# A change to a kernel

A Trainium2 kernel in raw Bass. Each change is traced through the code before it is run; then its result is given, and at the end why.

## The inputs

From the reference program:

~~~python
kernel_name = 'mk_adj_resnorm_d4_adj_r2_53b48c'
~~~

The reference program's inputs, by name, type and shape:

~~~text
x: float32 [8, 1024, 128]
adj: int32 [1024, 1024]
L0_gnn_W: float32 [8, 128, 16]
L0_gnn_a_src: float32 [8, 16]
L0_gnn_a_dst: float32 [8, 16]
L0_gnn_beta_tilde: float32 []
L0_gnn_W_out: float32 [128, 128]
L1_gnn_W: float32 [128, 128]
L1_gnn_a: float32 [256, 1]
L2_gnn_Wq: float32 [128, 128]
L2_gnn_bq: float32 [128]
L2_gnn_Wk: float32 [128, 128]
L2_gnn_bk: float32 [128]
L2_gnn_Wv: float32 [128, 128]
L2_gnn_bv: float32 [128]
L2_gnn_Wo: float32 [128, 128]
L2_gnn_bo: float32 [128]
L2_gnn_gamma: float32 [128]
L2_gnn_beta: float32 [128]
L3_gnn_wq: float32 [128, 128]
L3_gnn_bq: float32 [128]
L3_gnn_wk: float32 [128, 128]
L3_gnn_bk: float32 [128]
L3_gnn_wv: float32 [128, 128]
L3_gnn_bv: float32 [128]
L3_gnn_wo: float32 [128, 128]
L3_gnn_bo: float32 [128]
~~~

## The kernel

This version passes the check below. Parts that the changes do not touch are left out, as marked.

~~~python
import math
from contextlib import ExitStack
import concourse.bass as bass
from concourse import mybir
F32 = mybir.dt.float32
F16 = mybir.dt.float16
BF16 = mybir.dt.bfloat16
I32 = mybir.dt.int32
ALU = mybir.AluOpType
ACT = mybir.ActivationFunctionType
AX = mybir.AxisListType
P = 128
LANES = 2
LAYERS = 4
PHASES = LANES * LAYERS
HALF = 512
EPS_LN = 1e-5
EPS_LOG = 1e-6
ABSENT = -1e30
HEADS = (8, 1, 4, 4)
SLOPE = (0.2, 0.01)
TAU_START = 80.0
CLIP = 10.0
HD = 32
SPLIT_ROWS = 3 * HD
RING = 8
LAG = (4, 0, 2, 2)
RHOS = 4
def phase_plan(NT):
    groups = {0: [4] * (2 * NT), 1: [1] * NT, 2: [2] * (2 * NT), 3: [2] * (2 * NT)}
    tile0, group0, group_of = [], [], []
    n_groups = 0
    for k in range(PHASES):
        tile0.append(len(group_of))
        group0.append(n_groups)
        for size in groups[k // LANES]:
            group_of += [n_groups] * size
            n_groups += 1
    return tile0, group0, group_of
# ... lines 40 to 52 left out
def stage_weight(name):
    if name.startswith("max"):
        return 1
    return {"out": 10, "k": 6, "v": 8}.get(name, 4)
def build(nc, x, adj, w0, a0s, a0d, beta0, wo0, w1, a1, w2, b2, gamma2, beta2, w3, b3, out):
    B, N, D = x.shape
    NT = N // P
    assert D == P and N == 2 * HALF and B % LANES == 0
    PAIRS = B // LANES
    tile0, group0, group_of = phase_plan(NT)
    QSCALE = float(HD) ** -0.5
    x_index = {}
# ... lines 65 to 67 left out
    def before(k, per_layer):
        return sum(per_layer[j // LANES] for j in range(k))
    def filled0(k):
        return before(k, (8 * NT, 0, 4 * NT, 4 * NT))
    def finished0(k):
        return before(k, (8 * NT, NT, 4 * NT, 0))
    def evac0(k):
        return before(k, (2, 2, 2 * NT, 2))
    def rho0(k):
        return before(k, (8, 1, 0, 0))
    def chunks0(k):
        return before(k, (0, 0, 2 * NT, 0))
    def added0(k):
        return before(k, (0, 0, 2 * NT - 2, 0))
    ctx = ExitStack()
    with ctx:
        def sb(name, shape, dt=F32):
            return ctx.enter_context(nc.sbuf_tensor(name, shape, dt))
        def ps(name, shape):
            return ctx.enter_context(nc.psum_tensor(name, shape, F32))
        all_sems = []
        def sem(name, looped=True):
            s = ctx.enter_context(nc.semaphore(name))
            if looped:
                all_sems.append(s)
            return s
        edge = sb("edge", [P, NT, N])
        absent = sb("absent", [P, NT, N], BF16)
        ring = sb("ring", [P, RING, N])
        rho = sb("rho", [P, RHOS, N])
        xn = [sb(f"xn{s}", [P, NT, P]) for s in range(LANES)]
        xT = [sb(f"xT{s}", [P, N]) for s in range(LANES)]
        U = [sb(f"U{s}", [P, 2, N]) for s in range(LANES)]
# ... lines 101 to 112 left out
        wsd = [sb(f"wsd{l}", [P, 2 * HEADS[l]]) for l in range(2)]
# ... lines 114 to 126 left out
        nkap = [sb(f"nkap{s}", [P, 8]) for s in range(LANES)]
        wj = [sb(f"wj{s}", [P, NT, 8]) for s in range(LANES)]
# ... lines 129 to 140 left out
        psS = ps("psS", [P, 2, N])
        psU = ps("psU", [P, 2, HALF])
# ... lines 143 to 151 left out
        s_xr = sem("psX_read")
# ... lines 153 to 155 left out
        s_nkap = sem("minus_kappa_ready")
        s_dm = sem("dst_minus_top_ready")
        s_wj = sem("w_and_g_ready")
# ... lines 159 to 170 left out
        s_rho_ps = sem("rho_in_psum")
        s_rho = sem("rho_ready")
        s_scores = sem("scores_ready")
        s_filled = sem("tile_filled")
        s_finished = sem("tile_finished")
        s_used = sem("tile_group_used")
        s_evac = sem("sums_out_of_psum")
# ... lines 178 to 213 left out
        WEIGHTS = [("q", 2), ("k", 2), ("v", 2), ("o", 2), ("q", 3), ("k", 3), ("v", 3), ("o", 3)]
        def lane_of(k):
            return k % LANES
        def due(t, tiles, k):
            weights = [stage_weight(name) for name in side_uses(k)]
            return sum(sum(weights[:i]) * tiles < t * sum(weights) for i in range(len(weights)))
        def due_reader(t, tiles, k):
            group, lag = ((4, LAG[0]), (1, LAG[1]), (2, LAG[2]), (2, LAG[3]))[k // LANES]
            return due(max(0, t // group * group - lag), tiles, k)
        def chunks_before_norm(k):
            uses, tiles = side_uses(k), 4 * NT
            n = next(n for n in range(tiles) if due_reader(n + 1, tiles, k) > uses.index("out"))
            return (n - 1) // 2 if n >= 3 else 0
        block = ctx.enter_context(nc.Block())
        @block.sync
        def _(sp):
# ... lines 230 to 250 left out
            with sp.Fori(0, PAIRS) as pair:
# ... lines 252 to 254 left out
                for k in range(2 * LANES, PHASES):
                    l, s = k // LANES, lane_of(k)
                    if l == 3:
                        sp.wait_ge(s_used, group0[k - LANES + 1])
                    for m, (dst, parts) in enumerate(((qs[s], (0, 0, 1)), (ks[s], (0, 1, 0)))):
                        sp.wait_ge(s_hi, 2 * (k - 4) + m + 1)
# ... lines 261 to 280 left out
        def _(pool):
# ... lines 282 to 293 left out
            with pool.Fori(0, PAIRS) as pair:
# ... lines 295 to 298 left out
                def rstds(count):
                    nonlocal norms
                    for _ in range(count):
                        norms += 1
                        pool.wait_ge(s_veps, norms)
                        nc.gpsimd.tensor_tensor(rstd[:, :], veps[:, :], mhalf[:, :], ALU.pow).then_inc(s_rstd, 1)
                for k in range(PHASES):
                    l, s = k // LANES, lane_of(k)
                    norms_in_side = 0 if k == 0 else 2 if (k - 1) // LANES == 2 else 1
                    if l == 2:
                        n_added = added0(k)
                        for n in range(2 * NT):
# ... lines 311 to 313 left out
                            if n % NT:
                                pool.wait_ge(s_scaled, chunks0(k) + n + 1)
                                if n_added:
                                    pool.wait_ge(s_added, n_added)
                                part = U[s][:, 0, half * HALF:(half + 1) * HALF]
                                nc.gpsimd.tensor_tensor(part, part, chunk[:, n % 2, :], ALU.add).then_inc(s_added, 1)
                                n_added += 1
                    else:
                        rstds(norms_in_side)
                rstds(1)
                pool.sem_inc(s_done["pool"], 1)
                pool.wait_ge(s_go, pair + 1)
        @block.scalar
        def _(act):
            link_n = [0]
            def link(ins):
                link_n[0] += 1
                ins.then_inc(s_achain, 1)
                act.wait_ge(s_achain, link_n[0])
            act.wait_ge(s_load, 16 * N_LOADS)
            act.wait_ge(s_b, 1)
            act.wait_ge(s_ones, 2)
            nc.scalar.activation(betac[:, 2:3], betac[:, 1:2], ACT.Exp).then_inc(s_aset, 1)
            act.wait_ge(s_aset, 1)
            nc.scalar.activation(betac[:, 3:4], betac[:, 2:3], ACT.Ln, bias=ones[:, 0:1]).then_inc(s_aset, 1)
            for t in range(NT):
                act.wait_ge(s_adjr, t + 1)
                nc.scalar.activation(edge[:, t, :], adj_eps[t], ACT.Ln).then_inc(s_ln, 1)
            act.wait_ge(s_b, 2)
            act.wait_ge(s_ln, NT)
            for t in range(NT):
                nc.scalar.activation(edge[:, t, :], edge[:, t, :], ACT.Exp, scale=betac[:, 1:2]).then_inc(s_pw, 1)
            act.wait_ge(s_setup, 1)
            def gat_rho(k, h):
                l, s = k // LANES, lane_of(k)
                act.wait_ge(s_rho_ps, rho0(k) + h + 1)
                if h >= RHOS:
                    act.wait_ge(s_filled, filled0(k) + RHOS * NT)
                elif k >= 1:
                    act.wait_ge(s_filled, filled0(k))
                    act.wait_ge(s_finished, finished0(k))
                nc.scalar.activation(rho[:, h % RHOS, :], psS[:, (h + l) % 2, :], ACT.Exp,
                                     bias=rbias[s][:, h:h + 1], scale=1.0 - SLOPE[l]).then_inc(s_rho, 1)
            def side(k):
                for name in side_uses(k):
                    m = x_index[k, name]
                    s = lane_of(k + 1)
                    l = (k + 1) // LANES
                    n_gat = k + 1
                    if name == "xT":
                        act.wait_ge(s_xw, m + 1)
                        nc.scalar.activation(xT[s][:, :], psX[:, :], ACT.Copy).then_inc(s_xr, 1)
                    elif name == "top_bc":
                        act.wait_ge(s_tau, n_gat + 1)
                        nc.scalar.activation(kap[s][:, 0:HEADS[l]], tau[:, 0:HEADS[l]], ACT.Exp, scale=-1.0)\
                            .then_inc(s_kap, 1)
                    elif name in ("values0", "values1"):
                        half = int(name[-1])
                        H = HEADS[l]
                        act.wait_ge(s_dm, 2 * n_gat + half + 1)
                        nc.scalar.activation(wj[s][:, 4 * half:4 * half + 4, 0:H], dm[:, :, 0:H], ACT.Exp,
                                             scale=1.0 - SLOPE[l])
                        nc.scalar.activation(gj[:, :, 0:H], dm[:, :, 0:H], ACT.Exp, scale=SLOPE[l]).then_inc(s_wj, 1)
                    elif name in ("q", "k"):
                        q = name == "q"
                        act.wait_ge(s_xw, m + 1)
                        i = 2 * (k + 1 - 4) + (not q)
                        if i >= 1:
                            act.wait_ge(s_lo, i)
                        if i >= 2:
                            j = i // 2 - 1
                            act.wait_ge(s_stack[2 + j // LANES, j % LANES], 24 * 16)
                        nc.scalar.activation(tmp[:, :, :].rearrange("p a b -> p (a b)"), psX[:, :], ACT.Identity,
                                             bias=bcol[l, name][:, :], scale=QSCALE if q else 1.0).then_inc(s_xr, 1)
                        act.wait_ge(s_xr, m + 1)
                        nc.scalar.activation(hilo[:, 1 - q, 0, :], tmp[:, :, :].rearrange("p a b -> p (a b)"),
                                             ACT.Copy).then_inc(s_hi, 1)
                    elif name == "max_rows":
                        act.wait_ge(s_xw, m + 1)
                        nc.scalar.activation(mrow[:, :], psX[0:32, 0:P], ACT.Copy, scale=-1.0).then_inc(s_mrow, 1)
                        act.wait_ge(s_mrow, k + 1 - 6 + 1)
                        act.sem_inc(s_xr, 1)
                    yield
            def free_slot(t):
                if t >= RING:
                    act.wait_ge(s_used, group_of[t - RING] + 1)
            with act.Fori(0, PAIRS) as pair:
                link_n[0] = 0
                for _ in side(-1):
                    pass
                for k in range(PHASES):
                    l, s = k // LANES, lane_of(k)
                    stages = side(k)
                    done = 0
                    tiles = {0: 8 * NT, 1: NT, 2: 4 * NT, 3: 4 * NT}[l]
                    def advance(t):
                        nonlocal done
                        while done < due_reader(t, tiles, k):
                            next(stages)
                            done += 1
                    if l == 0:
                        act.wait_ge(s_nkap, k + 1)
                        n = 0
                        for g in range(2):
                            if g == 0:
                                for h in range(4):
                                    gat_rho(k, h)
                            for jt in range(NT):
                                for h in range(4 * g, 4 * g + 4):
                                    t = tile0[k] + n
                                    free_slot(t)
                                    act.wait_ge(s_rho, rho0(k) + h + 1)
                                    nc.scalar.activation(ring[:, t % RING, :], rho[:, h % RHOS, :], ACT.Relu,
                                                         bias=nkap[s][:, h:h + 1], scale=wj[s][:, jt, h:h + 1])\
                                        .then_inc(s_filled, 1)
                                    n += 1
                                    advance(n)
                            if g == 0:
                                for h in range(4, 8):
                                    gat_rho(k, h)
                            act.wait_ge(s_used, group0[k] + NT * (g + 1))
                            nc.scalar.activation(U[s][:, g, :], psU[:, :, :].rearrange("p a b -> p (a b)"),
                                                 ACT.Copy).then_inc(s_evac, 1)
                    elif l == 1:
                        act.wait_ge(s_nkap, k + 1)
                        gat_rho(k, 0)
                        for n in range(NT):
                            advance(n + 1)
                        act.wait_ge(s_used, group0[k] + NT)
                        nc.scalar.activation(U[s][:, 0, :], psU[:, :, :].rearrange("p a b -> p (a b)"),
                                             ACT.Copy).then_inc(s_evac, 1)
                        nc.scalar.activation(U[s][:, 1, :], psS[:, 0, :], ACT.Copy).then_inc(s_evac, 1)
                    else:
                        def reciprocals(n):
                            i = chunks0(k) + n
                            act.wait_ge(s_den, i + 1)
                            if i >= 2:
                                act.wait_ge(s_rden, i - 1)
                            nc.scalar.activation(den_log[:, n % 2, :], psU[:, 1, :], ACT.Ln).then_inc(s_evac, 1)
                            act.wait_ge(s_evac, evac0(k) + n + 1)
                            if i >= 2:
                                act.wait_ge(s_scaled, i - 1)
                            nc.scalar.activation(rden[:, n % 2, :], den_log[:, n % 2, :], ACT.Exp, scale=-1.0).then_inc(s_rden, 1)
                        def evacuate(half):
                            act.wait_ge(s_used, group0[k] + NT * (half + 1))
                            nc.scalar.activation(U[s][:, :, half * HALF:(half + 1) * HALF], psU[:, :, :],
                                                 ACT.Copy).then_inc(s_evac, 1)
                        for n in range(2 * NT):
                            for p in range(2):
                                t = tile0[k] + 2 * n + p
                                act.wait_ge(s_scores, 4 * NT * (k - 4) + 2 * n + p + 1)
                                free_slot(t)
                                nc.scalar.activation(ring[:, t % RING, :], psS[:, p, :], ACT.Exp).then_inc(s_filled, 1)
                                if l == 2 and n >= 1 and p == 1:
                                    reciprocals(n - 1)
                                if l == 3 and n == NT and p == 1:
                                    evacuate(0)
                                advance(2 * n + p + 1)
                        if l == 2:
                            reciprocals(2 * NT - 1)
                        else:
                            evacuate(1)
                    for _ in stages:
                        pass
                for _ in side(PHASES):
                    pass
                act.sem_inc(s_done["act"], 1)
                act.wait_ge(s_go, pair + 1)
        @block.vector
        def _(dve):
            link_n = [0]
            chain = [s_vset]
            def link(ins):
                link_n[0] += 1
                ins.then_inc(chain[0], 1)
                dve.wait_ge(chain[0], link_n[0])
# ... lines 490 to 495 left out
            for l in range(2):
                H = HEADS[l]
                for side_ in range(2):
                    link(nc.vector.tensor_tensor(prod, wcat[l][:, 0:P], a_row[l][:, side_ * P:(side_ + 1) * P], ALU.mult))
                    link(nc.vector.tensor_reduce(wsd[l][:, side_ * H:(side_ + 1) * H],
                                                 prod.rearrange("p (h f) -> p h f", h=H), AX.X, ALU.add))
                link(nc.vector.tensor_copy(wcat[l][:, P:P + H], wsd[l][:, H:2 * H]))
            link(nc.vector.memset(rho[:, 0, 256:512], 0.0))
            nc.vector.tensor_copy(wpad[:, :, :, 0:16],
                                  raw["o", 0].rearrange("p (g q r) -> p g q r", g=2, q=4)).then_inc(s_wpad, 1)
# ... lines 506 to 515 left out
            for i, (n, l) in enumerate(WEIGHTS):
                dve.wait_ge(s_wT, i + 1)
                nc.vector.tensor_copy(wt[l, n][:, :], psX[:, (i % 2) * HALF:(i % 2) * HALF + P]).then_inc(s_wTr, 1)
            for g in range(2):
                i = len(WEIGHTS) + g
                dve.wait_ge(s_wT, i + 1)
                nc.vector.tensor_copy(woutp[:, g, :], psX[:, (i % 2) * HALF:(i % 2) * HALF + P]).then_inc(s_wTr, 1)
            for l in (2, 3):
                link(nc.vector.tensor_scalar(bcol[l, "q"][:, :], bcol[l, "q"][:, :], QSCALE, None, ALU.mult))
# ... lines 525 to 530 left out
            def gat_prologue(k, name, m):
                l, s = (k + 1) // LANES, lane_of(k + 1)
                n, H, lam = k + 1, HEADS[l], 1.0 - SLOPE[l]
                if name == "tops":
                    dve.wait_ge(s_xw, m + 1)
                    nc.vector.tensor_reduce(mx[0:2 * H, :], psX[0:2 * H, :], AX.X, ALU.max).then_inc(s_xr, 1)
                    dve.wait_ge(s_xr, m + 1)
                    nc.vector.tensor_scalar(diag[0:2 * H, 0:2 * H], identf[0:2 * H, 0:2 * H], mx[0:2 * H, :], None,
                                            ALU.mult).then_inc(s_diag, 1)
                elif name == "top_bc":
                    dve.wait_ge(s_xw, m + 1)
                    nc.vector.tensor_copy(tops[:, 0:2 * H], psX[:, 0:2 * H]).then_inc(s_xr, 1)
                    dve.wait_ge(s_xr, m + 1)
                    link(nc.vector.tensor_tensor(tau[:, 0:H], tops[:, 0:H], tops[:, H:2 * H], ALU.add))
                    link(nc.vector.tensor_scalar(tau[:, 0:H], tau[:, 0:H], lam, -TAU_START, ALU.mult, ALU.add))
# ... lines 546 to 548 left out
                    dve.wait_ge(s_kap, n + 1)
                    nc.vector.tensor_scalar(nkap[s][:, 0:H], kap[s][:, 0:H], -1.0, None, ALU.mult).then_inc(s_nkap, 1)
                else:
                    half = int(name[-1])
                    jts = slice(4 * half, 4 * half + 4)
                    dve.wait_ge(s_xw, m + 1)
                    if 2 * n + half >= 1:
                        dve.wait_ge(s_wj, 2 * n + half)
                    v = psX[:, :].rearrange("p (t c) -> p t c", c=2 * P)
                    nc.vector.tensor_tensor(dm[:, :, 0:H], v[:, :, P:P + H],
                                            tops[:, H:2 * H].unsqueeze(1).broadcast_to([P, 4, H]), ALU.subtract)\
                        .then_inc(s_dm, 1)
                    dve.wait_ge(s_wj, 2 * n + half + 1)
                    if l == 0:
                        if half == 0:
                            dve.wait_ge(s_zeroed, s + 1)
                        nc.vector.tensor_copy(vpad[s][:, jts, :, 16:17], gj[:, :, 0:H].unsqueeze(3)).then_inc(s_vals, 1)
                        nc.vector.tensor_tensor(vpad[s][:, jts, :, 0:16],
                                                v[:, :, 0:P].rearrange("p t (h f) -> p t h f", h=H),
                                                gj[:, :, 0:H].unsqueeze(3).broadcast_to([P, 4, H, 16]), ALU.mult)\
                            .then_inc(s_xr, 1)
                    else:
                        nc.vector.tensor_copy(gcol[s][:, jts, :], gj[:, :, 0:1].broadcast_to([P, 4, 32]))\
                            .then_inc(s_vals, 1)
                        nc.vector.tensor_tensor(vals[s][:, jts, :], v[:, :, 0:P],
                                                gj[:, :, 0:1].broadcast_to([P, 4, P]), ALU.mult).then_inc(s_xr, 1)
            norms = [0]
            def normalise(dst, src):
# ... lines 577 to 589 left out
            def epilogue(k, name, m):
# ... lines 591 to 593 left out
                def spread(col0, per):
                    nc.vector.tensor_copy(rexp[:, :, :].rearrange("p t (h r) -> p t h r", h=4),
                                          rn[:, 0:NT * per].rearrange("p (t h) -> p t h", h=per)[:, :, col0:col0 + 4]
                                          .unsqueeze(3).broadcast_to([P, NT, 4, 32])).then_inc(s_rexp, 1)
                if name == "den":
                    per = {0: 8, 1: 1, 2: 4, 3: 4}[l]
                    if l == 3:
                        nc.vector.tensor_scalar(rn[:, 0:NT * per], psX[:, 0:NT * per], 1e-37, None, ALU.max)\
                            .then_inc(s_xr, 1)
                        dve.wait_ge(s_xr, m + 1)
                        link(nc.vector.reciprocal(rn[:, 0:NT * per], rn[:, 0:NT * per]))
                    else:
                        nc.vector.reciprocal(rn[:, 0:NT * per], psX[:, 0:NT * per]).then_inc(s_xr, 1)
                        dve.wait_ge(s_xr, m + 1)
                    if l != 1:
                        spread(0, per)
                elif name in ("norm0", "norm1"):
                    g = int(name[-1])
                    nc.vector.tensor_tensor(U[s][:, g, :], U[s][:, g, :], psX[:, :], ALU.mult).then_inc(s_xr, 1)
                    if l == 0 and g == 0:
                        spread(4, 8)
                elif name == "out":
                    if l == 1:
                        nc.vector.scalar_tensor_tensor(tmp[:, :, :], ps3, 0.0,
                                                       rn[:, 0:NT].unsqueeze(2).broadcast_to([P, NT, P]),
                                                       ALU.max, ALU.mult).then_inc(s_xr, 1)
                        dve.wait_ge(s_xr, m + 1)
                        link(nc.vector.tensor_tensor(tmp[:, :, :], tmp[:, :, :], xn[s][:, :, :], ALU.add))
                    else:
                        nc.vector.tensor_tensor(tmp[:, :, :], ps3, xn[s][:, :, :], ALU.add).then_inc(s_xr, 1)
                        dve.wait_ge(s_xr, m + 1)
                    if l == 2:
                        link(normalise(tmp, tmp))
# ... lines 627 to 632 left out
            def side(k):
                n_epilogue = len(side_uses(k)) - (len(side_uses(-1)) if k == -1 else 0)
                names = side_uses(k)
                in_epilogue = k >= 1
                for name in names:
                    m = x_index[k, name]
                    if name == "xT":
                        in_epilogue = False
                    l, s = (k + 1) // LANES, lane_of(k + 1)
                    if in_epilogue:
                        epilogue(k, name, m)
                    elif name in ("tops", "top_bc", "values0", "values1"):
                        gat_prologue(k, name, m)
                    elif name in ("q", "k"):
                        q = name == "q"
                        i = 2 * (k + 1 - 4) + (not q)
                        dve.wait_ge(s_hi, i + 1)
                        if i >= 2:
                            j = i // 2 - 1
                            dve.wait_ge(s_stack[2 + j // LANES, j % LANES], 24 * 16)
                        nc.vector.tensor_tensor(hilo[:, 1 - q, 1, :], tmp[:, :, :].rearrange("p a b -> p (a b)"),
                                                hilo[:, 1 - q, 0, :], ALU.subtract).then_inc(s_lo, 1)
                    elif name == "v":
                        dve.wait_ge(s_xw, m + 1)
                        nc.vector.tensor_tensor(vals[s][:, :, :], psX[:, :].rearrange("p (t d) -> p t d", d=P),
                                                bvB[l][:, :].unsqueeze(1).broadcast_to([P, NT, P]), ALU.add)\
                            .then_inc(s_xr, 1)
                    elif name.startswith("max") and name != "max_rows":
                        i = int(name[3:])
                        dve.wait_ge(s_xw, m + 1)
                        nc.vector.tensor_reduce(mpart[:, i // 2, i % 2:i % 2 + 1],
                                                psX[:, (i % 2) * HALF:(i % 2 + 1) * HALF], AX.X, ALU.max)\
                            .then_inc(s_xr, 1)
                        if i == 63:
                            dve.wait_ge(s_xr, m + 1)
                            nc.vector.tensor_reduce(mcol[:, :], mpart[:, :, :], AX.X, ALU.max).then_inc(s_mcol, 1)
                    yield
            def normalise_chunk(k, n):
                s, half, i = lane_of(k), n // NT, chunks0(k) + n
                dve.wait_ge(s_used, group0[k] + n + 1)
                dve.wait_ge(s_rden, i + 1)
                if n >= 2:
                    dve.wait_ge(s_added, added0(k) + sum(1 for j in range(n - 1) if j % NT))
                elif k == 5:
                    dve.wait_ge(s_added, added0(k))
                dst = chunk[:, n % 2, :] if n % NT else U[s][:, 0, half * HALF:(half + 1) * HALF]
                nc.vector.tensor_tensor(dst, psU[:, 0, :], rden[:, n % 2, :], ALU.mult).then_inc(s_scaled, 1)
            with dve.Fori(0, PAIRS) as pair:
                link_n[0] = 0
# ... lines 682 to 684 left out
                for k in range(PHASES):
# ... lines 686 to 689 left out
                    for n in range(tiles):
                        t = tile0[k] + n
                        slot = ring[:, t % RING, :]
                        if l == 0:
                            g, jt, h = n // 32, n % 32 // 4, n // 32 * 4 + n % 4
                            dve.wait_ge(s_filled, filled0(k) + n + 1)
                            nc.vector.scalar_tensor_tensor(slot, slot, kap[s][:, h:h + 1], edge[:, jt, :],
                                                           ALU.add, ALU.mult).then_inc(s_finished, 1)
                        elif l == 1:
                            if n == 0:
                                dve.wait_ge(s_rho, rho0(k) + 1)
                            dve.wait_ge(s_used, group_of[t - RING] + 1)
                            link(nc.vector.tensor_scalar(slot, rho[:, 0, :], wj[s][:, n, 0:1], kap[s][:, 0:1],
                                                         ALU.mult, ALU.max))
                            nc.vector.scalar_tensor_tensor(slot, absent[:, n, :], 0.0, slot,
                                                           ALU.is_equal, ALU.mult).then_inc(s_finished, 1)
                        elif l == 2:
                            dve.wait_ge(s_filled, filled0(k) + n + 1)
                            nc.vector.tensor_scalar(slot, slot, math.exp(-CLIP), math.exp(CLIP), ALU.max, ALU.min)\
                                .then_inc(s_finished, 1)
                            if n % 2 and n >= 3:
                                normalise_chunk(k, n // 2 - 1)
# ... lines 712 to 723 left out
        def _(pe):
# ... lines 725 to 735 left out
            for i, (n, l) in enumerate(WEIGHTS):
                if i >= 2:
                    pe.wait_ge(s_wTr, i - 1)
                nc.tensor.transpose(psX[:, (i % 2) * HALF:(i % 2) * HALF + P], raw[n, l], identf[:, :]).then_inc(s_wT, 1)
            pe.wait_ge(s_wpad, 1)
            for g in range(2):
# ... lines 742 to 748 left out
            def side(k):
                in_epilogue = k >= 1
                for name in side_uses(k):
# ... lines 752 to 757 left out
                    if m - turns >= 1:
                        pe.wait_ge(s_xr, m - turns)
                    if name == "den":
                        pe.wait_ge(s_evac, evac0(j) + 2)
                        if l == 0:
                            for t in range(NT):
# ... lines 764 to 766 left out
                        elif l == 1:
                            for t in range(NT):
                                ins = mm(psX[:, t:t + 1], U[s][:, 1, t * P:(t + 1) * P], selD[:, :],
                                         start=True, stop=True)
                        else:
                            for t in range(NT):
                                ins = mm(psX[:, t * 4:t * 4 + 4], U[s][:, 1, t * P:(t + 1) * P],
                                         identf[:, 0:P:32], start=True, stop=True)
                    elif name in ("norm0", "norm1"):
                        n_before = before(j, (2, 0, 0, 1))
                        pe.wait_ge(s_rexp, n_before + int(name[-1]) + 1)
                        for t in range(NT):
                            ins = mm(psX[:, t * P:(t + 1) * P], rexp[:, t, :], identf[:, :], start=True, stop=True)
                    elif name == "out":
                        if l == 2:
                            pe.wait_ge(s_added, added0(j + 1))
                        for t in range(NT):
                            o = psX[:, t * P:(t + 1) * P]
                            if l == 0:
                                mm(o, U[s][:, 0, t * P:(t + 1) * P], woutp[:, 0, :], start=True, stop=False)
                                ins = mm(o, U[s][:, 1, t * P:(t + 1) * P], woutp[:, 1, :], start=False, stop=True)
                            elif l == 1:
                                ins = nc.tensor.transpose(o, U[s][:, 0, t * P:(t + 1) * P], identf[:, :])
                            else:
                                mm(o, U[s][:, 0, t * P:(t + 1) * P], wt[l, "o"][:, :], start=True, stop=False)
                                ins = mm(o, ones[0:1, :], bo[l][:, :], start=False, stop=True)
                    elif name == "xT":
                        if l == 0:
                            pe.wait_ge(s_x_in[s], 16)
                        else:
                            pe.wait_ge(s_xn, k)
                        for t in range(NT):
                            ins = nc.tensor.transpose(psX[:, t * P:(t + 1) * P], xn[s][:, t, :], identf[:, :])
                    elif name == "tops":
                        H = HEADS[l]
                        for i in range(2):
                            ins = mm(psX[0:2 * H, i * HALF:(i + 1) * HALF], wsd[l][:, :],
                                     xT[s][:, i * HALF:(i + 1) * HALF], start=True, stop=True)
                    elif name == "top_bc":
                        H = HEADS[l]
                        pe.wait_ge(s_diag, k + 2)
                        ins = mm(psX[:, 0:2 * H], ones[0:2 * H, :], diag[0:2 * H, 0:2 * H], start=True, stop=True)
                    elif name in ("values0", "values1"):
                        for i in range(4):
                            t = 4 * int(name[-1]) + i
                            ins = mm(psX[:, i * 2 * P:i * 2 * P + P + HEADS[l]], xT[s][:, t * P:(t + 1) * P],
                                     wcat[l][:, :], start=True, stop=True)
                    elif name in ("q", "k"):
                        for i in range(2):
                            ins = mm(psX[:, i * HALF:(i + 1) * HALF], wt[l, name][:, :],
                                     xT[s][:, i * HALF:(i + 1) * HALF], start=True, stop=True)
                    elif name == "v":
                        for t in range(NT):
                            ins = mm(psX[:, t * P:(t + 1) * P], xT[s][:, t * P:(t + 1) * P], wt[l, "v"][:, :],
                                     start=True, stop=True)
                    elif name == "max_rows":
                        pe.wait_ge(s_mcol, j - 6 + 1)
                        ins = nc.tensor.transpose(psX[0:32, 0:P], mcol[:, :], identf[:, :])
                    else:
                        i = int(name[3:])
                        if i == 0:
                            pe.wait_ge(s_stack[l, s], 24 * 16)
                        h, t, jh = i // 16, i % 16 // 2, i % 2
                        ins = mm(psX[:, jh * HALF:(jh + 1) * HALF], qs[s][0:SPLIT_ROWS, h, t * P:(t + 1) * P],
                                 ks[s][0:SPLIT_ROWS, h, jh * HALF:(jh + 1) * HALF], start=True, stop=True)
                    ins.then_inc(s_xw, 1)
                    yield
            with pe.Fori(0, PAIRS) as pair:
                for _ in side(-1):
                    pass
                for k in range(PHASES):
                    l, s = k // LANES, lane_of(k)
                    stages = side(k)
                    done = 0
                    tiles = {0: 8 * NT, 1: NT, 2: 4 * NT, 3: 4 * NT}[l]
                    def advance(t):
                        nonlocal done
                        while done < due(t, tiles, k):
                            next(stages)
                            done += 1
                    if k >= 1:
                        pe.wait_ge(s_evac, evac0(k))
                        pe.wait_ge(s_filled, filled0(k))
                        pe.wait_ge(s_rho, rho0(k))
                        if chunks0(k):
                            pe.wait_ge(s_scaled, chunks0(k))
                    if l < 2:
                        pe.wait_ge(s_xr, x_index[k - 1, "values1"] + 1)
                        def rho_rows(h):
                            if h >= 2:
                                pe.wait_ge(s_rho, rho0(k) + h - 1)
                            for i in range(2):
                                ins = mm(psS[:, (h + l) % 2, i * HALF:(i + 1) * HALF], wsd[l][:, h:h + 1].broadcast_to([P, P]),
                                         xT[s][:, i * HALF:(i + 1) * HALF], start=True, stop=True)
                            ins.then_inc(s_rho_ps, 1)
                    if l == 0:
                        for h in range(6):
                            rho_rows(h)
                        for g in range(2):
                            if g == 1:
                                rho_rows(6)
                                rho_rows(7)
                                pe.wait_ge(s_evac, evac0(k) + 1)
                            for jt in range(NT):
                                n = 4 * (g * NT + jt)
                                pe.wait_ge(s_finished, finished0(k) + n + 4)
                                for i in range(2):
                                    for q in range(4):
                                        t = tile0[k] + n + q
                                        ins = mm(psU[q * 32:(q + 1) * 32, i, :], vpad[s][:, jt, 4 * g + q, :],
                                                 ring[:, t % RING, i * HALF:(i + 1) * HALF],
                                                 start=(jt == 0), stop=(jt == NT - 1))
                                ins.then_inc(s_used, 1)
                                advance(n + 4)
                    elif l == 1:
                        rho_rows(0)
                        for jt in range(NT):
                            t = tile0[k] + jt
                            q = jt % 4
                            pe.wait_ge(s_finished, finished0(k) + jt + 1)
                            for i in range(2):
                                tile = ring[:, t % RING, i * HALF:(i + 1) * HALF]
                                mm(psU[:, i, :], vals[s][:, jt, :], tile, start=(jt == 0), stop=(jt == NT - 1))
                                ins = mm(psS[q * 32:(q + 1) * 32, 0, i * HALF:(i + 1) * HALF], gcol[s][:, jt, :], tile,
                                         start=(jt < 4), stop=(jt >= 4))
                            ins.then_inc(s_used, 1)
                            advance(jt + 1)
                    else:
                        rows = SPLIT_ROWS + (l == 3)
                        pe.wait_ge(s_stack[l, s], (24 + (l == 3)) * 16)
                        pe.wait_ge(s_xr, x_index[k - 1, "v"] + 1)
                        def scores(n):
                            half, jt = n // NT, n % NT
                            cols = slice(half * HALF, (half + 1) * HALF)
                            for p in range(2):
                                if n >= 1:
                                    pe.wait_ge(s_filled, filled0(k) + 2 * (n - 1) + p + 1)
                                for i in range(2):
                                    o = psS[:, p, i * HALF:(i + 1) * HALF]
                                    h = 2 * p + i
                                    mm(o, ks[s][0:rows, h, jt * P:(jt + 1) * P], qs[s][0:rows, h, cols],
                                       start=True, stop=False)
                                    ins = mm(o, identb[:, :], absent[:, jt, cols], start=False, stop=True)
                                ins.then_inc(s_scores, 1)
                        def sums(n):
                            half, jt = n // NT, n % NT
                            if l == 2 and n >= 1:
                                pe.wait_ge(s_evac, evac0(k) + n)
                            if l == 3 and n == NT:
                                pe.wait_ge(s_evac, evac0(k) + 1)
                            if l == 2:
                                pe.wait_ge(s_finished, finished0(k) + 2 * n + 2)
                            else:
                                pe.wait_ge(s_filled, filled0(k) + 2 * n + 2)
                            for bank in (1, 0):
                                if l == 2 and n >= 1 and bank == 0:
                                    pe.wait_ge(s_scaled, chunks0(k) + n)
                                for h in range(4):
                                    t = tile0[k] + 2 * n + h // 2
                                    w = ones[:, 0:HD] if bank else vals[s][:, jt, h * HD:(h + 1) * HD]
                                    ins = mm(psU[h * 32:(h + 1) * 32, bank, :], w,
                                             ring[:, t % RING, (h % 2) * HALF:(h % 2 + 1) * HALF],
                                             start=(l == 2 or jt == 0), stop=(l == 2 or jt == NT - 1))
                                if l == 2 and bank == 1:
                                    ins.then_inc(s_den, 1)
                            ins.then_inc(s_used, 1)
                        scores(0)
                        for n in range(2 * NT):
                            if n + 1 < 2 * NT:
                                scores(n + 1)
                            sums(n)
                            advance(2 * n + 2)
                for _ in side(PHASES):
                    pass
                pe.sem_inc(s_done["pe"], 1)
                pe.wait_ge(s_go, pair + 1)
N_LOADS = 9 + 2 * (4 + 2 + 2)
_INS = ['x', 'adj', 'L0_gnn_W', 'L0_gnn_a_src', 'L0_gnn_a_dst', 'L0_gnn_beta_tilde', 'L0_gnn_W_out', 'L1_gnn_W',
# ... lines 945 to 947 left out
def program(nc, t, out):
    build(nc, t["x"], t["adj"], t["L0_gnn_W"], t["L0_gnn_a_src"], t["L0_gnn_a_dst"], t["L0_gnn_beta_tilde"],
          t["L0_gnn_W_out"], t["L1_gnn_W"], t["L1_gnn_a"],
          {n: t[f"L2_gnn_W{n}"] for n in "qkvo"}, {n: t[f"L2_gnn_b{n}"] for n in "qkvo"},
          t["L2_gnn_gamma"], t["L2_gnn_beta"],
          {n: t[f"L3_gnn_w{n}"] for n in "qkvo"}, {n: t[f"L3_gnn_b{n}"] for n in "qkvo"}, out)
def kernel(**inputs):
# ... lines 955 to 960 left out
    for name in _INS:
# ... lines 962 to 965 left out
        args[name] = nc.dram_tensor(f"in_{name}_dram", a.shape, _mybir.dt.from_np(a.dtype), kind="ExternalInput").ap()
    out = nc.dram_tensor("out_dram", inputs["x"].shape, _mybir.dt.float32, kind="ExternalOutput").ap()
# ... lines 968 to 971 left out
~~~

## The check

Each version is built for the chip and then run in the instruction-level simulator with its race detector on. The run must end, and the outputs must be finite and agree with the reference within bounds. A version can fail by a data race, a semaphore race, a deadlock, NaN or inf, wrong values, a read of memory that it has not written, or a refusal by the build. The simulator fills memory that was never written with NaN and refuses most reads of bytes that still belong to an earlier tile. The race detector takes semaphore waits and drains, with what follows from them, as order. Queue order serves between TensorE's matmuls and transposes, except in the row-tile case below; on another engine it does not order a compute instruction's write after an earlier compute instruction's read, whatever the distance. It also counts as data races, when nothing orders them, two engines on one PSUM bank and 32-partition quadrant, reads included; two matmuls from different row tiles of one tiling mode into one bank and quadrant; and two Pool instructions in which different Q7 cores both read or both write the same 16 partitions, the cores being counted from each operand's start partition. A wait on an engine's compute instruction covers its earlier compute instructions. Most reads of SBUF or PSUM bytes last written under another tensor's name are refused, padding included.

## Change 1, to the kernel above

~~~diff
--- before.py
+++ after.py
@@ -351,7 +351,8 @@
                     act.wait_ge(s_filled, filled0(k) + RHOS * NT)
                 elif k >= 1:
                     act.wait_ge(s_filled, filled0(k))
-                    act.wait_ge(s_finished, finished0(k))
+                    if k - 1 >= LANES:
+                        act.wait_ge(s_finished, finished0(k))
                 nc.scalar.activation(rho[:, h % RHOS, :], psS[:, (h + l) % 2, :], ACT.Exp,
                                      bias=rbias[s][:, h:h + 1], scale=1.0 - SLOPE[l]).then_inc(s_rho, 1)
             def side(k):
@@ -397,6 +398,27 @@
             def free_slot(t):
                 if t >= RING:
                     act.wait_ge(s_used, group_of[t - RING] + 1)
+            def gat_fill(k, n):
+                s, t = lane_of(k), tile0[k] + n
+                h, jt = n // (4 * NT) * 4 + n % 4, n % (4 * NT) // 4
+                free_slot(t)
+                act.wait_ge(s_rho, rho0(k) + h + 1)
+                nc.scalar.activation(ring[:, t % RING, :], rho[:, h % RHOS, :], ACT.Relu,
+                                     bias=nkap[s][:, h:h + 1], scale=wj[s][:, jt, h:h + 1]).then_inc(s_filled, 1)
+            def gat_start(k):
+                act.wait_ge(s_nkap, k + 1)
+                act.wait_ge(s_wj, 2 * (k + 1))
+                if k < LANES:
+                    for h in range(4):
+                        gat_rho(k, h)
+                    for n in range(4):
+                        gat_fill(k, n)
+                else:
+                    gat_rho(k, 0)
+            def gat_sums_out(k, g):
+                act.wait_ge(s_used, group0[k] + NT * (g + 1))
+                nc.scalar.activation(U[lane_of(k)][:, g, :], psU[:, :, :].rearrange("p a b -> p (a b)"),
+                                     ACT.Copy).then_inc(s_evac, 1)
             with act.Fori(0, PAIRS) as pair:
                 link_n[0] = 0
                 for _ in side(-1):
@@ -412,31 +434,23 @@
                             next(stages)
                             done += 1
                     if l == 0:
-                        act.wait_ge(s_nkap, k + 1)
-                        n = 0
-                        for g in range(2):
-                            if g == 0:
-                                for h in range(4):
-                                    gat_rho(k, h)
-                            for jt in range(NT):
-                                for h in range(4 * g, 4 * g + 4):
-                                    t = tile0[k] + n
-                                    free_slot(t)
-                                    act.wait_ge(s_rho, rho0(k) + h + 1)
-                                    nc.scalar.activation(ring[:, t % RING, :], rho[:, h % RHOS, :], ACT.Relu,
-                                                         bias=nkap[s][:, h:h + 1], scale=wj[s][:, jt, h:h + 1])\
-                                        .then_inc(s_filled, 1)
-                                    n += 1
-                                    advance(n)
-                            if g == 0:
+                        if k == 0:
+                            gat_start(k)
+                        for n in range(4, 8 * NT):
+                            if n == 4 * NT:
                                 for h in range(4, 8):
                                     gat_rho(k, h)
-                            act.wait_ge(s_used, group0[k] + NT * (g + 1))
-                            nc.scalar.activation(U[s][:, g, :], psU[:, :, :].rearrange("p a b -> p (a b)"),
-                                                 ACT.Copy).then_inc(s_evac, 1)
+                            gat_fill(k, n)
+                            if n == 4 * NT + 3:
+                                gat_sums_out(k, 0)
+                            advance(n + 1)
+                        for _ in stages:
+                            pass
+                        gat_start(k + 1)
+                        gat_sums_out(k, 1)
                     elif l == 1:
-                        act.wait_ge(s_nkap, k + 1)
-                        gat_rho(k, 0)
+                        if k > LANES:
+                            gat_start(k)
                         for n in range(NT):
                             advance(n + 1)
                         act.wait_ge(s_used, group0[k] + NT)
@@ -831,6 +845,17 @@
                                  ks[s][0:SPLIT_ROWS, h, jh * HALF:(jh + 1) * HALF], start=True, stop=True)
                     ins.then_inc(s_xw, 1)
                     yield
+            def rho_rows(k, h):
+                l, s = k // LANES, lane_of(k)
+                if h == 0:
+                    pe.wait_ge(s_xr, x_index[k - 1, "xT"] + 1)
+                if rho0(k) + h >= 2:
+                    pe.wait_ge(s_rho, rho0(k) + h - (l == 0))
+                for i in range(2):
+                    ins = mm(psS[:, (h + l) % 2, i * HALF:(i + 1) * HALF],
+                             wsd[l][:, h:h + 1].broadcast_to([P, P]), xT[s][:, i * HALF:(i + 1) * HALF],
+                             start=True, stop=True)
+                ins.then_inc(s_rho_ps, 1)
             with pe.Fori(0, PAIRS) as pair:
                 for _ in side(-1):
                     pass
@@ -847,27 +872,30 @@
                     if k >= 1:
                         pe.wait_ge(s_evac, evac0(k))
                         pe.wait_ge(s_filled, filled0(k))
-                        pe.wait_ge(s_rho, rho0(k))
+                        if l >= 1:
+                            pe.wait_ge(s_rho, rho0(k))
                         if chunks0(k):
                             pe.wait_ge(s_scaled, chunks0(k))
-                    if l < 2:
+                    if l == 0:
+                        if k == 0:
+                            rho_rows(k, 0)
+                            rho_rows(k, 1)
+                        for h in range(2, 6):
+                            rho_rows(k, h)
                         pe.wait_ge(s_xr, x_index[k - 1, "values1"] + 1)
-                        def rho_rows(h):
-                            if h >= 2:
-                                pe.wait_ge(s_rho, rho0(k) + h - 1)
-                            for i in range(2):
-                                ins = mm(psS[:, (h + l) % 2, i * HALF:(i + 1) * HALF], wsd[l][:, h:h + 1].broadcast_to([P, P]),
-                                         xT[s][:, i * HALF:(i + 1) * HALF], start=True, stop=True)
-                            ins.then_inc(s_rho_ps, 1)
-                    if l == 0:
-                        for h in range(6):
-                            rho_rows(h)
                         for g in range(2):
                             if g == 1:
-                                rho_rows(6)
-                                rho_rows(7)
                                 pe.wait_ge(s_evac, evac0(k) + 1)
                             for jt in range(NT):
+                                if jt == NT - 1:
+                                    if g == 0:
+                                        rho_rows(k, 6)
+                                        rho_rows(k, 7)
+                                    else:
+                                        for _ in stages:
+                                            pass
+                                        for h in range(2 if k + 1 < LANES else 1):
+                                            rho_rows(k + 1, h)
                                 n = 4 * (g * NT + jt)
                                 pe.wait_ge(s_finished, finished0(k) + n + 4)
                                 for i in range(2):
@@ -879,7 +907,9 @@
                                 ins.then_inc(s_used, 1)
                                 advance(n + 4)
                     elif l == 1:
-                        rho_rows(0)
+                        if k > LANES:
+                            rho_rows(k, 0)
+                        pe.wait_ge(s_xr, x_index[k - 1, "values1"] + 1)
                         for jt in range(NT):
                             t = tile0[k] + jt
                             q = jt % 4
~~~

### Trace

1. Inventory, in diff order.
 - `gat_rho`: `s_finished` wait kept only for `k - 1 >= LANES`; buffer `rho`.
 - New Act helpers `gat_fill` (ring, `s_filled`), `gat_start` (`s_nkap`, `s_wj`, rho, four fills) and `gat_sums_out` (`s_used`, psU to U, `s_evac`).
 - Act l == 0 body: fills run from n = 4, the sums of g = 0 leave at n = 35, `gat_start(k + 1)` comes before `gat_sums_out(k, 1)`.
 - Act l == 1: `gat_start` only for k = 3.
 - PE `rho_rows(k, h)` lifted out: `s_xr` on xT, `s_rho`, psS, `s_rho_ps`.
 - PE phase head: `s_rho` wait only for l >= 1; heads 2..5 at the head, heads 6 and 7 at g = 0, jt = 7, and the next phase's heads 0 and 1 (or 0) at g = 1, jt = 7.
 - PE l == 1: head 0 only for k = 3.

2. Does the dropped `s_finished` wait expose rho? It is dropped for k = 1 and 2. Their predecessors are l = 0 phases, in which DVE works on `slot`, `kap` and `edge`, never on rho. Act's own Relu reads are covered by `s_filled >= filled0(k)` (64 and 128). For k = 3 the predecessor reads `rho[:, 0, :]` on DVE, and the wait remains. No race here.

3. Phase 0 start. PE issues heads 0 and 1; `rho0(0) + h >= 2` is false for both. Head 2 waits `s_rho >= 1`, head 5 waits `s_rho >= 4`. Act in `gat_start(0)` waits `s_nkap >= 1` and `s_wj >= 2`, both supplied by `side(-1)`, then runs `gat_rho` 0..3 on `s_rho_ps` 1..4. These interleave: head 2 follows rho 0, head 3 follows rho 1. `s_rho_ps` reaches 6. Bank reuse also holds: head h overwrites psS half h % 2 only after `s_rho >= h - 1`, which covers the Act read of head h - 2.

4. Is the xT read by the early heads covered? Head 0 waits `s_xr >= x_index[k - 1, "xT"] + 1`, the increment attached to Act's copy into `xT[s]`. Later heads sit behind it on PE. Closed.

5. Middle of phase 0. PE at g = 0, jt = 7 has released 7 groups and issues head 6, waiting `s_rho >= 5`. Act at n = 32 runs `gat_rho(0, 4)`, needing `s_rho_ps >= 5` (it is 6) and `s_filled >= 32` (n = 31 is filled; t = 31 needs group 5). Rho 4 and 5 make `s_rho` 6, so PE issues heads 6 and 7, and Act takes rho 6 and 7. `s_rho_ps` is 8.
 Act fills n = 32..35. For t = 35 the slot owner is tile 27, group 6, so `s_used >= 7` is met. Then `gat_sums_out(0, 0)` waits `s_used >= 8`; PE gives it after `s_finished >= 32`. Act raises `s_evac` to 1, which PE's `pe.wait_ge(s_evac, evac0(k) + 1)` at g = 1 accepts. The first half therefore moves.

6. End of phase 0 on PE. At g = 1, jt = 7, 15 groups are used. Act's last fill, t = 63, needs tile 55, group 13, so 14 suffices; Act is not held by this PE position. PE drains its side stages. `side_uses` and parts of the side stages and of the DVE loop are left out, but DVE's last tiles need only Act's fills. PE then issues heads (1, 0), waiting `s_rho >= 8 + 0 - 1 = 7`, and (1, 1), waiting 8. All eight rhos of phase 0 exist, so both pass. `s_rho_ps` is 8 + 2 = 10. The last group is summed after `s_finished >= 64`, and `s_used` is 16.

7. End of phase 0 on Act. After n = 63 the stages are drained, then the order is
 `gat_start(k + 1)`
 `gat_sums_out(k, 1)`.
 With k = 0, `gat_start(1)` has 1 < LANES, so it loops `for h in range(4): gat_rho(k, h)`. Head 0 needs `s_rho_ps >= rho0(1) + 1 = 9`, head 1 needs 10, head 2 needs 11. Only 10 have been produced before PE enters phase 1. Who makes the eleventh?

8. PE phase 1 head, in order:
 `pe.wait_ge(s_evac, evac0(k))`
 `pe.wait_ge(s_filled, filled0(k))`
 and only afterwards `for h in range(2, 6): rho_rows(k, h)`.
 `evac0(1)` is 2. `s_filled >= 64` is met. The value of `s_evac` is 1, from `gat_sums_out(0, 0)`. The second increment is in `gat_sums_out(0, 1)`, which Act's program places behind `gat_start(1)`.
 Act therefore waits at head 2 for `s_rho_ps` 11, which only PE's `rho_rows(1, 2)` can give; PE waits for `s_evac` 2, which only Act's following instruction can give.

9. Could another increment break the cycle? Every printed `.then_inc(s_evac, 1)` is in the Act stream: GAT sums, `reciprocals`, `evacuate`. The `evac0` table gives exactly 2 for each l = 0 phase, both from the sums. `s_rho_ps` is raised only in `rho_rows`. Side work cannot help, since PE's phase-0 stages are drained and its phase-1 stages begin in `advance`, after the blocked wait. The diff leaves the `s_evac` wait in place; its hunk narrows only the `s_rho` line beside it. The cycle stands on every schedule, in the first pair.

10. Remaining places. The handover from phase 1 to 2 is different: `gat_start(2)` takes only head 0, which PE issues before its last group of phase 1, so `s_rho_ps` reaches 17 without phase 2's head. That handover has no such cycle. For k = 2, l = 1 head 0 goes to psS half 1, with `s_rho >= 16` covering both earlier reads. For k = 3 the wait is 17, after Act's earlier rho. The early fills of phase 1 (t = 64..67) would need group 14, `s_used >= 15`, which is already available; they are never reached.
 U, rbias and the DVE stage order are partly in left-out lines and do not bear on the cycle.

11. Weighing. The rho, psS, xT and ring accesses traced up to the stop have closing waits, so no race is seen to come earlier. The certain fault is the mutual wait at the boundary between phases 0 and 1: Act at `s_rho_ps >= 11` before the second sums evacuation, PE at `s_evac >= 2` before head 2. The forecast is a deadlock, met before any output is stored.

Verdict before the run: it deadlocks (chance of passing: 2 in 100).

### Result

The version deadlocked.

~~~text
DeadlockException: Deadlock detected!
simulate(): machine quiescent with 22 timeline(s) still parked — deadlock:
  core 0 I-105: parked on SemWait { wait: SyncWait { sync_type: semaphore, id: 118, ant_name: Some("qk_full_and_hi_ready"), wait_mode: sem_ge_imm, wait_value: Some(1), wait_reg: None }, receive_overhead_ns: 0 }
  core 0 I-1895: parked on SemWait { wait: SyncWait { sync_type: semaphore, id: 129, ant_name: Some("tile_filled"), wait_mode: sem_ge_imm, wait_value: Some(65), wait_reg: None }, receive_overhead_ns: 7 }
  core 0 I-304: parked on SemWait { wait: SyncWait { sync_type: semaphore, id: 114, ant_name: Some("variance_ready"), wait_mode: sem_ge_imm, wait_value: Some(1), wait_reg: None }, receive_overhead_ns: 35 }
[cut]
~~~

## Trying a fix

Steps 7 to 9 found it. In the cut message, `tile_filled` 65 matches DVE's first phase-1 wait, `filled0(1) + 1`. Act supplies fill 65 only behind rho head 2. PE's `s_evac` wait must therefore follow heads 2 to 5, yet precede the sums that overwrite `psU`.

~~~diff
--- before.py
+++ after.py
@@ -871,5 +871,6 @@
                             done += 1
                     if k >= 1:
-                        pe.wait_ge(s_evac, evac0(k))
+                        if l >= 1:
+                            pe.wait_ge(s_evac, evac0(k))
                         pe.wait_ge(s_filled, filled0(k))
                         if l >= 1:
@@ -883,4 +884,6 @@
                         for h in range(2, 6):
                             rho_rows(k, h)
+                        if k >= 1:
+                            pe.wait_ge(s_evac, evac0(k))
                         pe.wait_ge(s_xr, x_index[k - 1, "values1"] + 1)
                         for g in range(2):
~~~

PE can now raise `s_rho_ps` to 14 while Act reaches `s_rho` 12, makes four fills and evacuates the last sums. The moved wait still precedes every phase-1 write to `psU`. The early heads touch only `psS`, and their `s_rho` waits cover each half's previous read. Handovers into phases 2 and 3 keep their guards. A second fault in the unprinted DVE stage order is the main risk, but the printed counts agree, so a pass is likely. Chance of passing: 90 in 100.

The patched version passed the check.

The run confirms that the first deadlock is gone and that the simulator finds no second fault; the patched version was not run on a chip. The two waits of the cycle are not among the printed lines of the message, but the patch moves only PE's `s_evac` wait. The fix text asks for too much where it says that this wait must follow heads 2 to 5: Act takes heads 0 to 3 before it evacuates the last sums, so only heads 2 and 3 have to come before the wait. The patch cures the fault and gives up no part of the change: all early heads and fills stay. `psU` is still guarded by the moved wait. Phase 2 takes one early head, which PE issues before its last group of phase 1, and for phase 3 Act still evacuates phase 2's sums before `gat_start(3)`, so no other printed place needs mending.

## Why change 1 failed

The rule comes from the code: each queue runs in program order, so two engines must not each wait for an increment that stands behind the other's wait. Before the change PE also waited on `s_evac` ahead of its heads, but Act emptied both sums before the next phase's `gat_rho`. A chip would hang too (not run); the hang page of the Trainium skill lists unsatisfiable semaphore waits as a cause.

The trace in hindsight. The forecast of a deadlock was right. Steps 7 and 8 decided it, and they hold. Step 6 leaned on left-out DVE lines for the end of phase 0; the parked wait's threshold fits a DVE already in phase 1. Step 10 set aside U, rbias and the DVE stage order, rightly for the cycle; beyond it they are checked only in the simulator, by the patched version's pass. The trace named no second fault, and none showed.

To carry over. When one engine's start of the next phase is moved ahead of its last step of the current phase, count how many items it now consumes there, and check that the producer issues that many before it waits for the postponed step.
